# A change to a kernel

A Trainium2 kernel in raw Bass. Each change is traced through the code before it is run; then its result is given, and at the end why.

## The inputs

The reference program's inputs, by name, type and shape:

~~~text
L0_attn_u: float32 [2, 2048, 128]
L0_attn_in_proj_w: float32 [642, 128]
L0_attn_conv_w: float32 [384, 4]
L0_attn_conv_b: float32 [384]
L0_attn_conv_w_bw: float32 [384, 4]
L0_attn_conv_b_bw: float32 [384]
L0_attn_dt_bias: float32 [2]
L0_attn_dt_bias_bw: float32 [2]
L0_attn_A_log: float32 [2]
L0_attn_A_b_log: float32 [2]
L0_attn_D: float32 [2]
L0_attn_D_b: float32 [2]
L0_attn_norm_w: float32 [256]
L0_attn_out_proj_w: float32 [128, 256]
L0_ffn_gate_w: float32 [8, 128]
L0_ffn_gate_b: float32 [8]
L0_ffn_expert_bias: float32 [8]
L0_ffn_w1: float32 [8, 128, 512]
L0_ffn_b1: float32 [8, 512]
L0_ffn_w2: float32 [8, 512, 128]
L0_ffn_b2: float32 [8, 128]
L0_c: float32 [2, 128]
L0_wmod: float32 [128, 768]
~~~

## The kernel

This version passes the check below. Parts that the changes do not touch are left out, as marked.

~~~python
from contextlib import ExitStack
import numpy as np
import concourse.bass as bass
from concourse import mybir
F32 = mybir.dt.float32
BF16 = mybir.dt.bfloat16
ALU = mybir.AluOpType
ACT = mybir.ActivationFunctionType
AX_X = mybir.AxisListType.X
P = 128
B, L, DM = 2, 2048, 128
NH, HD, NS = 2, 128, 64
DI = NH * HD
KC = 4
HALO = KC - 1
NE, FF = 8, 512
EPS = 1e-5
TPB = L // P
BT = 4
BLK = BT * P
NBLK = TPB // BT
NG = 3
STEPS = 2 * NBLK
CHUNKS = STEPS * BT
NDT = NH
ZW = DI + NDT
FC = FF // P
MASKED = -30000.0
NTOK = B * L
REGION_BITS = 13
REGION = 1 << REGION_BITS
assert REGION >= NTOK + 2 * P
NSLOT = NTOK // P + NE - 1
ROW = 2 * DM + 4
W1C = FF + FC
RR = 6
RW = 4
# ... lines 38 to 44 stand in the diff
    return (b, 1, NBLK - 1 - s) if s < NBLK else (b, 0, s - NBLK)
def chunk_of(Q):
    b, q = divmod(Q, CHUNKS)
    return (b, 1, TPB - 1 - q) if q < TPB else (b, 0, q - TPB)
def proj_at(S):
    b, s = divmod(S, STEPS)
    if s < 2:
        return NBLK * b + s + 2
    if s >= 6 and b + 1 < B:
        return NBLK * (b + 1) + s - 6
    return None
def gate_at(S):
    return 1 if S == 0 else proj_at(S - 1)
def out_at(S, lag):
    b, s = divmod(S - lag, STEPS)
    if S < lag:
        return None
# ... lines 62 to 67 stand in the diff
    for g in (2, 0, 1):
        yield ("raw", 0, g)
# ... lines 70 to 74 left out
    for m in (0, 1):
        yield ("z", 0, m)
# ... lines 77 to 120 stand in the diff
    USE[_key] = len(USE)
def build(nc, u, w_xbc, w_zdt, conv_w, conv_b, dt_bias, a_log, d_skip, norm_w, w_out, gate_w, gate_b,
          w1, w2, b2, c_t, wmod, out):
    ctx = ExitStack()
    with ctx:
        def sb(name, shape, dt=F32):
            return ctx.enter_context(nc.sbuf_tensor(name, shape, dt))
        def sem(name):
            return ctx.enter_context(nc.semaphore(name))
        bank = [ctx.enter_context(nc.psum_tensor(f"bank{i}", [P, 512], F32)) for i in range(8)]
# ... lines 131 to 134 left out
        cw = sb("cw", [P, 2, NG, KC])
# ... lines 136 to 147 left out
        row = sb("row", [P, B, 4, DM])
        ident = sb("ident", [P, P])
        identb = sb("identb", [P, P], BF16)
        incl = sb("incl", [P, 2, P])
        strict = sb("strict", [P, 2, P])
# ... lines 153 to 159 stand in the diff
        pcol = sb("pcol", [P, 1])
        mhalf = sb("mhalf", [P, 2 * TPB])
        pick = sb("pick", [3 * NH * TPB, TPB, P], BF16)
        rank8 = sb("rank8", [P, NE])
        region0 = sb("region0", [P, NE])
# ... lines 165 to 171 stand in the diff
        zs = sb("zs", [P, (NBLK + 1) * BT, DI])
        yzb = sb("yzb", [P, (NBLK + 1) * BT, DI])
# ... lines 174 to 199 left out
        prod = sb("prod", [P, BLK])
        cx = sb("cx", [P, 2, NH, BLK])
# ... lines 202 to 208 stand in the diff
        es = sb("es", [P, 2, NH, P])
        ms = sb("ms", [P, 2, NH, P])
# ... lines 211 to 215 left out
        yT = sb("yT", [P, BT, DI])
        h2c = xn
        rows = sb("rows", [P, RB * BT, ROW])
        ROWS = rows[:, :, :].rearrange("p k c -> p (k c)")
        b2r = ROWS[0:B2K, 0:NE * DM].rearrange("p (e c) -> p e c", e=NE)
# ... lines 221 to 223 left out
        mv2 = sb("mv2", [P, 2, BT, 2])
        ve2 = sb("ve2", [P, BT])
        rs2 = sb("rs2", [P, 2, BT])
        lg = sb("lg", [P, BT, NE])
        mx = sb("mx", [P, 2, BT])
        hot = sb("hot", [P, 2, BT, NE])
        pos = sb("pos", [P, BT, NE])
        posf = sb("posf", [P, BT])
        cand = sb("cand", [P, BT, NE])
        s_mod = sem("s_mod")
        s_x = [sem(f"s_x{i}") for i in range(2 * B)]
# ... lines 235 to 240 stand in the diff
        s_ab = sem("s_ab")
# ... lines 242 to 250 left out
        s_full = [sem(f"s_full{k}") for k in range(2)]
        s_free = [sem(f"s_free{k}") for k in range(2)]
# ... lines 253 to 257 left out
        s_zt = sem("s_zt")
# ... lines 259 to 267 left out
        s_tap0 = sem("s_tap0")
        s_tap = sem("s_tap")
# ... lines 270 to 272 left out
        s_tapb = sem("s_tapb")
# ... lines 274 to 279 left out
        s_sg = sem("s_sg")
# ... lines 281 to 285 left out
        s_yz = sem("s_yz")
# ... lines 287 to 294 left out
        s_rs2 = sem("s_rs2")
        s_xn2 = sem("s_xn2")
        s_h2a = sem("s_h2a")
        s_h2 = sem("s_h2")
# ... lines 299 to 302 left out
        s_scat = [sem(f"s_scat{i}") for i in range(RB)]
# ... lines 304 to 319 left out
        s_gd = sem("s_gd")
# ... lines 321 to 323 left out
        at = [0]
# ... lines 325 to 330 stand in the diff
        ntile = over(NE)
        cum = over(NE)
        coef = over(NE)
        slot_i = over(NSLOT)
        behind = over(2 * NE * NSLOT).rearrange("p (k e s) -> p k e s", k=2, e=NE)
        slot_v = over(2 * NSLOT).rearrange("p (k s) -> p k s", k=2)
# ... lines 337 to 344 stand in the diff
        flag = over(2).rearrange("p (a c) -> p a c", a=2)
        gsel = over(2 * DM).rearrange("p (a c) -> p a c", a=2)
# ... lines 347 to 352 left out
        def hold(eng, signal, value):
            eng.wait_ge(signal, value)
# ... lines 355 to 363 left out
        def side(u):
            return bank[6 + u % 2]
        def at_raw(b, k):
            return HALO + (k + (POSR - NBLK) * b) * BLK
# ... lines 368 to 373 left out
        def wait_free(eng, u):
            eng.wait_ge(s_free[u % 2], u // 2 + 1)
# ... lines 376 to 379 left out
        LASTG = B * NBLK - 1
# ... lines 381 to 384 left out
        def _(sp_):
# ... lines 386 to 395 left out
            for dst, src in (
# ... lines 397 to 400 left out
                (gbias[:, :, :], gate_b.partition_broadcast(P)),
            ):
# ... lines 403 to 410 stand in the diff
                return sp_.value_load(slot_r[0:1, 0, s:s + 1], min_val=0, max_val=SPARE)
            def load_w1(s, first):
                if s >= RW:
                    sp_.wait_ge(s_hra, s - RW + 1)
                    sp_.wait_ge(s_hrb, s - RW + 1)
# ... lines 416 to 436 left out
        def _(pool):
            n = [0]
            def link(ins):
                n[0] += 1
                ins.then_inc(s_const, 1)
                hold(pool, s_const, n[0])
# ... lines 443 to 450 left out
            def reciprocal_deviation(A):
                hold(pool, s_mv, A + 1)
                pool.tensor_scalar(ve[:, :], mv[:, :, 1], EPS, 1.0, ALU.add, ALU.mult).then_inc(s_ve, 1)
                hold(pool, s_ve, A + 1)
                pool.tensor_tensor(rstd[:, :], ve[:, :], mhalf[:, 0:BT], ALU.pow).then_inc(s_rstd, 1)
# ... lines 456 to 494 left out
            def raw_bc_there(S):
                b, d, blk = step_of(S)
# ... lines 497 to 507 left out
            const(pool.iota(pcol[:, :], pattern=[[0, 1]], base=0, channel_multiplier=1,
# ... lines 509 to 527 stand in the diff
            def norms(b, d, t0, t1, squares):
                hold(pool, s_sq, squares)
                nrn[0] += 1
                pool.tensor_scalar(rt[:, t0:t1], ssq[:, b, d, t0:t1], 0.25 / DI, EPS, ALU.mult,
                                   ALU.add).then_inc(s_rt, 1)
                hold(pool, s_rt, nrn[0])
                pool.tensor_tensor(rn[:, b, d, t0:t1], rt[:, t0:t1], mhalf[:, 0:t1 - t0], ALU.pow).then_inc(s_rn, 1)
            def forward_norms(g):
                b, i = divmod(g, NBLK)
                norms(b, 0, BT * i, BT * i + BT, CHUNKS * b + TPB + BT * (i + 1))
            def second_deviation(g):
                a = g % 2
                hold(pool, s_mv2, g + 1)
                pool.tensor_scalar(ve2[:, :], mv2[:, a, :, 1], EPS, 1.0, ALU.add, ALU.mult).then_inc(s_ve2, 1)
                hold(pool, s_ve2, g + 1)
# ... lines 543 to 560 stand in the diff
                    k = (g % RB) * BT + j
# ... lines 562 to 568 stand in the diff
                pool.tensor_tensor(b2r[:, :, :], b2r[:, :, :], b2p[:, :, :], ALU.subtract).then_inc(s_b2, 1)
                hold(pool, s_b2, 3)
                pool.tensor_copy(b2p[32:64, :, :], b2r[32:64, :, :]).then_inc(s_b2, 1)
                pool.tensor_copy(b2p[64:96, :, :], b2r[64:96, :, :]).then_inc(s_b2, 1)
                hold(pool, s_b2, 5)
                pool.tensor_tensor(b2r[64:96, :, :], b2r[64:96, :, :], b2p[64:96, :, :], ALU.subtract).then_inc(s_b2, 1)
                hold(pool, s_b2, 6)
                pool.tensor_copy(b2p[64:96, :, :], b2r[64:96, :, :]).then_inc(s_b2, 1)
# ... lines 577 to 618 stand in the diff
                      allow_small_or_imprecise_dtypes=True).then_inc(s_tab, 1)
            pool.iota(slot_i, pattern=[[1, NSLOT]], base=0, channel_multiplier=0,
# ... lines 621 to 643 left out
        def _(act):
# ... lines 645 to 655 left out
            def keep_raw(A, g):
                b, i = divmod(A, NBLK)
                u = USE["raw", A, g]
                c0 = at_raw(b, NBLK - 1 - i)
                wait_full(act, u)
                act.activation(raw[:, g, c0:c0 + BLK], side(u)[:, :], ACT.Copy).then_inc(s_free[u % 2], 1)
            def tanh_z(A, m):
                u = USE["z", A, m]
                k = 2 * A + m
                wait_full(act, u)
                if k >= 1:
                    wait_free(act, USE["z", (k - 1) // 2, (k - 1) % 2])
                act.activation(zt[:, :], side(u)[:, :], ACT.Tanh, scale=0.5).then_inc(s_zt, 1)
# ... lines 669 to 681 left out
            def tap0_bc(S):
                b, d, k = step_of(S)
                wait_free(act, USE["raw", NBLK * b + NBLK - 1 - k, 2])
                if S >= 1:
                    act.wait_ge(s_bc, S)
                act.activation(accb[:, :], raw[:, NH, at_raw(b, k):at_raw(b, k) + BLK], ACT.Identity,
                               bias=cb[:, d, NH:NG], scale=cw[:, d, NH, KC - 1:KC]).then_inc(s_tap0b, 1)
# ... lines 689 to 696 left out
            def tanh_bc(S):
                if S >= 2:
                    act.wait_ge(s_sg, BT * (S - 1))
                act.wait_ge(s_tapb, HALO * (S + 1))
                act.activation(bc[:, S % 2, :], accb[:, :], ACT.Tanh).then_inc(s_thb, 1)
            def tanh_x(S, g):
                if S >= 2:
                    act.wait_ge(s_sg, BT * (S - 1))
                act.wait_ge(s_tap, HALO * (NH * S + g + 1))
                act.activation(cx[:, S % 2, g, :], bank[1][:, :], ACT.Tanh).then_inc(s_th, 1)
            def two_c(S):
                act.wait_ge(s_bc, S + 1)
                if S >= 2:
                    act.wait_ge(s_m, BT * (S - 1))
                act.activation(cc[0:NS, S % 2, :], bc[NS:2 * NS, S % 2, :], ACT.Copy)
                act.activation(cc[NS:2 * NS, S % 2, :], bc[NS:2 * NS, S % 2, :], ACT.Copy).then_inc(s_cc, 1)
# ... lines 713 to 733 left out
            def squares(Q):
                b, d, t = chunk_of(Q)
                act.wait_ge(s_yz, Q + 1)
                if Q >= 1:
                    act.wait_ge(s_sq, Q)
                act.activation(junk[:, :], gated(Q), ACT.Square, accum_out=ssq[:, b, d, t:t + 1]).then_inc(s_sq, 1)
            def forward(g):
                b, i = divmod(g, NBLK)
                act.wait_ge(s_rn, b * (NBLK + 1) + i + 2)
                for j in range(BT):
                    last = act.activation(yzf[:, g % 2, j, :], yzf[:, g % 2, j, :], ACT.Copy,
                                          scale=rn[:, b, 0, BT * i + j:BT * i + j + 1])
                last.then_inc(s_y1, 1)
# ... lines 747 to 788 left out
            two_c(0)
            tap0_bc(1)
# ... lines 791 to 851 stand in the diff
                act.wait_ge(s_eT, s + 1)
                if s >= 2:
                    act.wait_ge(s_h1, s - 1)
                act.activation(hTs[:, s % 2, :], bank[s % 2][:, 0:P], ACT.Copy).then_inc(s_eTc, 1)
# ... lines 856 to 872 left out
        def _(pe):
# ... lines 874 to 910 left out
            def project(A, g):
                u = USE["raw", A, g]
                take(pe, u)
                wait_free(pe, USE["xT", A])
                pe.matmul(side(u)[:, :], wx[:, g * P:(g + 1) * P], hT[:, NBLK - 1 - A % NBLK, :],
                          start=True, stop=True).then_inc(s_full[u % 2], 1)
# ... lines 917 to 924 left out
            def prepare(Q):
                b, d, t = chunk_of(Q)
                S, j = divmod(Q, BT)
                c0 = (t % BT) * P
                tx, sg = bank[0], bank[2 + Q % 2]
# ... lines 930 to 938 left out
                pe.transpose(tx[:, DI:DI + NS], bc[0:NS, S % 2, c0:c0 + P], ident[0:NS, 0:NS]).then_inc(s_tx, 1)
# ... lines 940 to 943 left out
                pe.matmul(sg[:, DI + P:DI + 2 * P], pick[:, t, :], eparts[:, b, d, :], start=True, stop=True)
                pe.matmul(sg[:, 0:DI], identb[:, :], negm[:, d, :, :].rearrange("p h i -> p (h i)"),
# ... lines 946 to 952 stand in the diff
                b, d, t = chunk_of(Q)
# ... lines 954 to 972 left out
                pe.matmul(ys[:, 0:DI], cs[:, Q % 2, :], st[:, Q % 2, :], start=False, stop=True,
                          skip_group_check=True).then_inc(s_ys, 1)
# ... lines 975 to 994 left out
            def h2_turn(g):
# ... lines 996 to 1001 left out
            def logits(g):
                u = USE["lg", g]
                take(pe, u)
                wait_free(pe, USE["h2", g])
                for j in range(BT):
                    last = pe.matmul(side(u)[:, j * NE:(j + 1) * NE], h2c[:, j, :], gw[:, :], start=True, stop=True)
                last.then_inc(s_full[u % 2], 1)
            def ranks(g):
                u = USE["rk", g]
                take(pe, u)
# ... lines 1012 to 1019 stand in the diff
                last = pe.matmul(bank[0][:, m * B:(m + 1) * B], wm[:, m * DM:(m + 1) * DM], csil[:, :], start=True, stop=True)
# ... lines 1021 to 1042 left out
            pe.wait_ge(s_scaled, 1)
            prepare(0)
# ... lines 1045 to 1097 stand in the diff
                pe.wait_ge(s_rb[s % RR], 16 * (s // RR + 1))
                if s >= 2:
                    pe.wait_ge(s_eTc, s - 1)
                pe.transpose(bank[s % 2][:, 0:P], rr[:, s % RR, 0:DM], ident[:, :]).then_inc(s_eT, 1)
            def hidden(s):
                pe.wait_ge(s_eTc, s + 1)
                pe.wait_ge(s_w1[s % RW], 16 * (s // RW + 1))
                for f in range(FC):
# ... lines 1106 to 1109 left out
                    c0 = (f % 2) * P
# ... lines 1111 to 1140 left out
        def _(dve):
# ... lines 1142 to 1193 left out
            def link(ins):
                cnt[0] += 1
                ins.then_inc(s_dve, 1)
                dve.wait_ge(s_dve, cnt[0])
# ... lines 1198 to 1236 left out
            def cut_starts(b):
# ... lines 1238 to 1245 left out
                dve.tensor_copy(ep[0:W, :], esplit[0:W, 0, :])
# ... lines 1247 to 1264 stand in the diff
                                         in1=bank[1][:, :], op0=ALU.add, op1=ALU.mult).then_inc(s_gx, 1)
            def gate_bc(S):
                dve.wait_ge(s_thb, S + 1)
                dve.scalar_tensor_tensor(out=bc[:, S % 2, :], in0=bc[:, S % 2, :], scalar=1.0, in1=accb[:, :],
                                         op0=ALU.add, op1=ALU.mult).then_inc(s_bc, 1)
            def mix(Q):
                b, d, t = chunk_of(Q)
                sg = bank[2 + Q % 2]
                c0 = (t % BT) * P
# ... lines 1274 to 1296 left out
            def gate_y(Q):
# ... lines 1298 to 1301 left out
                if d == 0 and j == 0:
                    g = NBLK * b + S % STEPS - NBLK
# ... lines 1304 to 1309 stand in the diff
                b, i = divmod(g, NBLK)
# ... lines 1311 to 1318 left out
            def residual(g):
# ... lines 1320 to 1322 left out
                if g >= RB:
                    dve.wait_ge(s_scat[g % RB], 64 * (g // RB))
                dve.tensor_tensor(rows[:, r:r + BT, DM:2 * DM], side(u)[:, :].rearrange("p (j c) -> p j c", j=BT),
                                  xs[:, BT * g:BT * g + BT, :], ALU.add).then_inc(s_free[u % 2], 1)
# ... lines 1327 to 1332 stand in the diff
                    dve.wait_ge(s_st2, BT * g + j + 1)
                    last = dve.bn_aggr(mv2[:, a, j, :], st2[:, j, :])
                last.then_inc(s_mv2, 1)
            def second_norm(g):
                b, a, r = g // NBLK, g % 2, (g % RB) * BT
                dve.wait_ge(s_rs2, g + 1)
# ... lines 1339 to 1342 left out
                last.then_inc(s_xn2, 1)
# ... lines 1344 to 1350 stand in the diff
            def choose(g):
# ... lines 1352 to 1368 left out
            def place(g):
                a, r = g % 2, (g % RB) * BT
                u = USE["rk", g]
                V = BT * NE
# ... lines 1373 to 1388 stand in the diff
            def gates_of_rows():
# ... lines 1390 to 1392 left out
                g2 = row[:, :, 0:4:3, :]
# ... lines 1394 to 1451 left out
            for h in range(NH):
                for b in range(B):
# ... lines 1454 to 1477 stand in the diff
                    dve.wait_ge(s_b2, 10)
                    dve.wait_ge(s_gate, 1)
                    dve.memset(rows[:, :, 2 * DM:], 0.0).then_inc(s_tail, 1)
# ... lines 1481 to 1519 stand in the diff
            place(LASTG)
            phase_end(dve)
            nt = [0]
            def tab(ins):
                nt[0] += 1
# ... lines 1525 to 1533 stand in the diff
            tab(dve.tensor_reduce(ntile, tiles_gt, AX_X, ALU.add))
            dve.tensor_scalar(coef, ntile, -float(P), float(REGION), ALU.mult, ALU.add)
            tab(dve.tensor_copy(cum[:, 0:1], ntile[:, 0:1]))
            dve.tensor_copy(padi, padf).then_inc(s_padi, 1)
# ... lines 1538 to 1626 left out
~~~

## The check

Each version is built for the chip and then run in the instruction-level simulator with its race detector on. The run must end, and the outputs must be finite and agree with the reference within bounds. A version can fail by a data race, a semaphore race, a deadlock, NaN or inf, wrong values, a read of memory that it has not written, or a refusal by the build. The simulator fills memory that was never written with NaN and refuses most reads of bytes that still belong to an earlier tile.

## Change 1, to the kernel above

~~~diff
--- before.py
+++ after.py
@@ -38,7 +38,9 @@
 B2K = 96
 NSTEP = B * STEPS
 NCH = B * CHUNKS
-RB = 2
+RB = 3
+LA = 3
+TAILG = B * NBLK - 2
 POSR = 2 * NBLK - 2
 def step_of(S):
     b, s = divmod(S, STEPS)
@@ -62,6 +64,9 @@
     if s > NBLK:
         return NBLK * b + s - NBLK - 1
     return NBLK * b - 1 if s == 0 and b >= 1 else None
+TURN_AT = {(2, 3): 0, (3, 1): 1, (3, 3): 2, (4, 1): 3}
+NORM_AT = {(2, 2): 0, (3, 0): 1, (3, 2): 2, (4, 0): 3}
+STAT_AT = {(2, 1): 0, (2, 3): 1, (3, 1): 2, (3, 3): 3}
 def side_order():
     for A in (0, 1):
         yield ("xT", A)
@@ -77,44 +82,42 @@
     yield ("pfx", 0)
     yield ("erow", 0)
     for S in range(NSTEP):
-        A, A1, g, g1 = proj_at(S), gate_at(S), out_at(S, 0), out_at(S, 1)
+        A, A1, g, g1, g2 = proj_at(S), gate_at(S), out_at(S, 0), out_at(S, 1), out_at(S, 2)
         b, s = divmod(S, STEPS)
         nxt = b + 1 if b + 1 < B else None
         for j in range(BT):
             if A is not None and j == 0:
+                yield ("raw", A, 0)
+                yield ("raw", A, 1)
+            if g2 is not None and j == 0:
+                yield ("lg", g2)
+            if A is not None and j == 1:
                 yield ("raw", A, 2)
-                yield ("raw", A, 0)
-            if A is not None and j == 1:
-                yield ("raw", A, 1)
-            if g1 is not None and j == 1:
-                yield ("h2", g1)
-            if A1 is not None and j == 1:
-                yield ("z", A1, 0)
             if g is not None and j == 2:
                 yield ("yT", g, 0)
                 yield ("yT", g, 1)
-            if g1 is not None and j == 2:
-                yield ("lg", g1)
+            if A1 is not None and j == 2:
+                yield ("z", A1, 0)
+            if g2 is not None and j == 2:
+                yield ("rk", g2)
             if g is not None and j == 3:
                 yield ("o", g)
-            if g1 is not None and j == 3:
-                yield ("rk", g1)
             if A1 is not None and j == 3:
                 yield ("z", A1, 1)
+            if g1 is not None and j == 3:
+                yield ("h2", g1)
             if nxt is not None:
-                if s in (2, 3) and j == 2:
-                    yield ("xT", NBLK * nxt + 2 * (s - 2))
-                if s in (3, 4) and j == 0:
-                    yield ("xT", NBLK * nxt + 2 * (s - 3) + 1)
-                if s == 4 and j == 1:
+                if (s, j) in TURN_AT:
+                    yield ("xT", NBLK * nxt + TURN_AT[s, j])
+                if (s, j) == (4, 2):
                     yield ("dt", nxt)
-                if s == 5 and j == 3:
+                if (s, j) == (6, 0):
                     yield ("pfx", nxt)
-                if s == 6 and j == 2:
+                if (s, j) == (6, 2):
                     yield ("erow", nxt)
     last = B * NBLK - 1
-    for key in (("h2", last - 1), ("yT", last, 0), ("yT", last, 1), ("lg", last - 1), ("o", last), ("rk", last - 1),
-                ("h2", last), ("lg", last), ("rk", last)):
+    for key in (("lg", last - 2), ("yT", last, 0), ("yT", last, 1), ("rk", last - 2), ("h2", last - 1), ("o", last),
+                ("lg", last - 1), ("rk", last - 1), ("h2", last), ("lg", last), ("rk", last)):
         yield key
 USE = {}
 for _key in side_order():
@@ -153,7 +156,6 @@
         negm = sb("negm", [P, 2, NH, P], BF16)
         ones = sb("ones", [P, P])
         skip = sb("skip", [P, 2 * NH, P])
-        w2s = sb("w2s", [P, NE, FC, DM])
         b2p = sb("b2p", [B2K, NE, DM], BF16)
         b2one = sb("b2one", [B2K, P], BF16)
         padrow = sb("padrow", [P, ROW])
@@ -165,7 +167,7 @@
         xs = sb("xs", [P, B * TPB, DM])
         ids = sb("ids", [P, B * TPB])
         count = sb("count", [P, NE])
-        nextrow = sb("nextrow", [P, 2, BT, NE])
+        nextrow = sb("nextrow", [P, 2, NE])
         RAWW = HALO + POSR * BLK + HALO
         RAW = sb("raw", [P, NG * RAWW])
         raw = RAW[:, :].rearrange("p (g c) -> p g c", g=NG)
@@ -202,7 +204,7 @@
         bc = sb("bc", [P, 2, BLK])
         cc = sb("cc", [P, 2, BLK])
         cs = sb("cs", [P, 2, P])
-        lseg = sb("lseg", [P, 2, NH, P])
+        lseg = sb("lseg", [P, LA, NH, P])
         TM = 2
         xt = sb("xt", [P, TM, DI])
         bs = sb("bs", [P, TM, NH, NH, NS])
@@ -235,6 +237,7 @@
         s_win = sem("s_win")
         s_small = sem("s_small")
         s_wf = sem("s_wf")
+        s_b2in = sem("s_b2in")
         s_const = sem("s_const")
         s_fill0 = sem("s_fill0")
         s_csil = sem("s_csil")
@@ -325,6 +328,8 @@
         def over(n):
             at[0] += n
             return RAW[:, at[0] - n:at[0]]
+        w2s = over(NE * FC * DM).rearrange("p (e f c) -> p e f c", e=NE, f=FC)
+        ZS = zs[:, :, :].rearrange("p t c -> p (t c)")
         NM = NTOK // P
         tiles_gt = over(NE * NM).rearrange("p (e m) -> p e m", e=NE)
         m128 = over(NM)
@@ -337,8 +342,8 @@
         slot_r = over(2 * NSLOT).bitcast(mybir.dt.int32).rearrange("p (k s) -> p k s", k=2)
         padf = over(NE)
         padi = over(NE).bitcast(mybir.dt.int32)
-        rr = over(RR * ROW).rearrange("p (a c) -> p a c", a=RR)
-        w1b = over(RW * W1C).rearrange("p (a c) -> p a c", a=RW)
+        rr = ZS[:, 0:RR * ROW].rearrange("p (a c) -> p a c", a=RR)
+        w1b = ZS[:, RR * ROW:RR * ROW + RW * W1C].rearrange("p (a c) -> p a c", a=RW)
         gdiff = over(DM)
         hTs = over(2 * P).rearrange("p (a c) -> p a c", a=2)
         hr = over(2 * FF).rearrange("p (a c) -> p a c", a=2)
@@ -403,8 +408,10 @@
                 sp_.dma_start(dst, src).then_inc(s_small, 16)
             load_x(3)
             load_x(2)
-            for dst, src in ((w2s[:, :, :, :], w2), (b2r, b2.partition_broadcast(B2K))):
-                sp_.dma_start(dst, src).then_inc(s_wf, 16)
+            sp_.dma_start(b2r, b2.partition_broadcast(B2K)).then_inc(s_b2in, 16)
+            sp_.wait_ge(s_tap, HALO * NH * NSTEP)
+            sp_.wait_ge(s_tapb, HALO * NSTEP)
+            sp_.dma_start(w2s[:, :, :, :], w2).then_inc(s_wf, 16)
             sp_.wait_ge(s_phase, 4)
             sp_.wait_ge(s_tabv, 1)
             def first_row(s):
@@ -509,19 +516,19 @@
                             allow_small_or_imprecise_dtypes=True))
             const(pool.iota(region0[:, :], pattern=[[REGION, NE]], base=0, channel_multiplier=0,
                             allow_small_or_imprecise_dtypes=True))
-            link(pool.iota(nextrow[:, 0, 0, :], pattern=[[REGION, NE]], base=0, channel_multiplier=0,
+            link(pool.iota(nextrow[:, 0, :], pattern=[[REGION, NE]], base=0, channel_multiplier=0,
                            allow_small_or_imprecise_dtypes=True))
             assert n[0] == NCONST, n[0]
             hold_dma(pool, s_fill0, NFILL0)
             pool.dma_start(routed[SPARE:SPARE + P, :], padrow[:, :]).then_inc(s_pad, 16)
             def decay_rows(Q):
                 b, d, t = chunk_of(Q)
-                if Q % CHUNKS < 2:
+                if Q % CHUNKS == 0:
                     hold(pool, s_a, b + 1)
-                if Q >= 2:
-                    hold(pool, s_sg, Q - 1)
+                if Q >= LA:
+                    hold(pool, s_sg, Q - LA + 1)
                 for h in range(NH):
-                    last = pool.tensor_scalar(lseg[:, Q % 2, h, :], strict[:, d, :],
+                    last = pool.tensor_scalar(lseg[:, Q % LA, h, :], strict[:, d, :],
                                               av[:, b, col(d, h, t)], 1.0, ALU.mult, ALU.mult)
                 last.then_inc(s_L, 1)
             nrn = [0]
@@ -543,18 +550,31 @@
                 if g >= 2:
                     hold(pool, s_xn2, g - 1)
                 pool.tensor_tensor(rs2[:, a, :], ve2[:, :], mhalf[:, 0:BT], ALU.pow).then_inc(s_rs2, 1)
+            def second_norm(g):
+                b, a, r = g // NBLK, g % 2, (g % RB) * BT
+                hold(pool, s_rs2, g + 1)
+                for j in range(BT):
+                    last = pool.tensor_scalar(rows[:, r + j, 0:DM], rows[:, r + j, DM:2 * DM], mv2[:, a, j, 0:1],
+                                              rs2[:, a, j:j + 1], ALU.subtract, ALU.mult)
+                last.then_inc(s_xn2, 1)
+                hold(pool, s_xn2, g + 1)
+                pool.tensor_tensor(rows[:, r:r + BT, 0:DM], rows[:, r:r + BT, 0:DM],
+                                   row[:, b, 2, :].unsqueeze(1).broadcast_to([P, BT, DM]), ALU.mult).then_inc(s_h2a, 1)
             def shift(g):
-                b = g // NBLK
-                sl = slice((g % RB) * BT, (g % RB) * BT + BT)
+                b, r = g // NBLK, (g % RB) * BT
                 hold(pool, s_h2a, g + 1)
-                pool.tensor_tensor(rows[:, sl, 0:DM], rows[:, sl, 0:DM],
+                pool.tensor_tensor(rows[:, r:r + BT, 0:DM], rows[:, r:r + BT, 0:DM],
                                    row[:, b, 1, :].unsqueeze(1).broadcast_to([P, BT, DM]), ALU.add).then_inc(s_h2, 1)
+            def numbers(g):
+                r = (g % RB) * BT
                 hold(pool, s_tail, 1)
-                pool.tensor_copy(rows[:, sl, 2 * DM:2 * DM + 1].rearrange("p j c -> p (j c)"),
+                if g >= RB:
+                    hold(pool, s_scat[g % RB], 64 * (g // RB))
+                pool.tensor_copy(rows[:, r:r + BT, 2 * DM:2 * DM + 1].rearrange("p j c -> p (j c)"),
                                  ids[:, BT * g:BT * g + BT]).then_inc(s_id, 1)
                 hold(pool, s_id, g + 1)
+            def scatter(g):
                 hold(pool, s_h2, g + 1)
-            def scatter(g):
                 wait_free(pool, USE["o", g])
                 hold_dma(pool, s_pos, g + 1)
                 for j in range(BT):
@@ -562,7 +582,7 @@
                     pool.indirect_dma_start(routed[:, :], bass.IndirectOffsetOnAxis(ap=rowat[:, k, :].bitcast(mybir.dt.uint32), axis=0),
                                             rows[:, k, :], None).then_inc(s_scat[g % RB], 16)
             def cut_b2():
-                hold(pool, s_wf, 32)
+                hold(pool, s_b2in, 16)
                 pool.memset(b2one[:, :], 0.0).then_inc(s_b2, 1)
                 pool.tensor_copy(b2p[:, :, :], b2r[:, :, :]).then_inc(s_b2, 1)
                 hold(pool, s_b2, 2)
@@ -577,42 +597,48 @@
                 for k in range(3):
                     pool.memset(b2one[32 * k:32 * k + 1, :], 1.0).then_inc(s_b2, 1)
                 hold(pool, s_b2, 10)
-            decay_rows(0)
-            decay_rows(1)
+            for Q in range(LA):
+                decay_rows(Q)
             raw_bc_there(1)
             taps_bc(1, 2)
+            taps_bc(1, 1)
             for Q in range(NCH):
                 S, j = divmod(Q, BT)
                 b, s = divmod(S, STEPS)
-                if Q + 2 < NCH:
-                    decay_rows(Q + 2)
-                if j == 0 and out_at(S, 0) is not None:
-                    forward_norms(out_at(S, 0))
+                g, g1, g2 = out_at(S, 0), out_at(S, 1), out_at(S, 2)
+                nxt = b + 1 if b + 1 < B else None
+                if j == 0 and g is not None:
+                    forward_norms(g)
+                if Q + LA < NCH:
+                    decay_rows(Q + LA)
                 if j == 0 and S + 1 < NSTEP:
-                    taps_bc(S + 1, 1)
-                if j == 1 and S + 1 < NSTEP:
                     taps_bc(S + 1, 0)
-                if j == 3 and S + 2 < NSTEP:
+                if s == NBLK and j == 1:
+                    norms(b, 1, 0, TPB, CHUNKS * b + TPB)
+                if nxt is not None and (s, j) in NORM_AT:
+                    reciprocal_deviation(NBLK * nxt + NORM_AT[s, j])
+                if j == 1 and g1 is not None:
+                    second_deviation(g1)
+                    second_norm(g1)
+                if j == 2 and g1 is not None:
+                    shift(g1)
+                    numbers(g1)
+                if j == 2 and S + 2 < NSTEP:
                     raw_bc_there(S + 2)
                     taps_bc(S + 2, 2)
-                if s == NBLK and j == 1:
-                    norms(b, 1, 0, TPB, CHUNKS * b + TPB)
-                if s in (2, 3) and b + 1 < B and j in (0, 2):
-                    reciprocal_deviation(NBLK * (b + 1) + 2 * (s - 2) + j // 2)
-                if j == 3 and out_at(S, 0) is not None:
-                    second_deviation(out_at(S, 0))
-                if j == 0 and out_at(S, 1) is not None:
-                    shift(out_at(S, 1))
-                if j == 0 and out_at(S, 2) is not None:
-                    scatter(out_at(S, 2))
+                if j == 3 and S + 2 < NSTEP:
+                    taps_bc(S + 2, 1)
+                if j == 3 and g2 is not None:
+                    scatter(g2)
                 if S == 3 and j == 2:
                     cut_b2()
+            second_deviation(LASTG - 1)
+            forward_norms(LASTG)
+            numbers(LASTG - 1)
             scatter(LASTG - 2)
-            shift(LASTG - 1)
-            forward_norms(LASTG)
             second_deviation(LASTG)
+            numbers(LASTG)
             scatter(LASTG - 1)
-            shift(LASTG)
             scatter(LASTG)
             phase_end(pool)
             pool.iota(m128, pattern=[[P, NM]], base=0, channel_multiplier=0,
@@ -791,61 +817,71 @@
             tap0_x(1, 0)
             tokens_major(0)
             decays(0)
+            def conv_first(S, j):
+                if S == 0 and j == 1:
+                    tanh_x(1, 0)
+                    tanh_bc(1)
+                    tap0_x(1, 1)
+                elif S == 0 and j == 2:
+                    tanh_x(1, 1)
+                    two_c(1)
+                    tap0_bc(2)
+                    tap0_x(2, 0)
+                elif j == 1:
+                    if S + 1 < NSTEP:
+                        tanh_x(S + 1, 1)
+                        tanh_bc(S + 1)
+                    if S + 2 < NSTEP:
+                        tap0_x(S + 2, 0)
+                elif j == 2:
+                    if S + 1 < NSTEP:
+                        two_c(S + 1)
+                    if S + 2 < NSTEP:
+                        tap0_bc(S + 2)
+                elif j == 3 and S + 2 < NSTEP:
+                    tanh_x(S + 2, 0)
+                    tap0_x(S + 2, 1)
             for Q in range(NCH):
                 S, j = divmod(Q, BT)
                 b, s = divmod(S, STEPS)
                 A, A1, g, g1 = proj_at(S), gate_at(S), out_at(S, 0), out_at(S, 1)
                 nxt = b + 1 if b + 1 < B else None
+                if Q >= 1:
+                    squares(Q - 1)
                 if Q + 1 < NCH:
                     tokens_major(Q + 1)
                     decays(Q + 1)
-                if Q >= 1:
-                    squares(Q - 1)
-                if S + 1 < NSTEP:
-                    if j == 0:
-                        tanh_x(S + 1, 0)
-                    if j == 1:
-                        tap0_x(S + 1, 1)
-                    if j == 2:
-                        tanh_bc(S + 1)
-                        tanh_x(S + 1, 1)
-                        two_c(S + 1)
+                conv_first(S, j)
+                if g is not None and j == 0:
+                    forward(g)
                 if A is not None and j == 0:
+                    keep_raw(A, 0)
+                    keep_raw(A, 1)
+                if A is not None and j == 1:
                     keep_raw(A, 2)
-                    keep_raw(A, 0)
-                if S + 2 < NSTEP and j == 2:
-                    tap0_bc(S + 2)
-                if S + 2 < NSTEP and j == 3:
-                    tap0_x(S + 2, 0)
-                if g is not None and j == 1:
-                    forward(g)
-                if A is not None and j == 1:
-                    keep_raw(A, 1)
-                if g1 is not None and j == 1:
-                    second_T(g1)
-                if A1 is not None and j == 1:
-                    tanh_z(A1, 0)
                 if g is not None and j == 2:
                     out_T(g, 0)
                     out_T(g, 1)
+                if A1 is not None and j == 2:
+                    tanh_z(A1, 0)
                 if A1 is not None and j == 3:
                     tanh_z(A1, 1)
+                if g1 is not None and j == 3:
+                    second_T(g1)
                 if nxt is not None:
-                    if s in (2, 3) and j == 2:
-                        modulate(NBLK * nxt + 2 * (s - 2))
-                    if s in (3, 4) and j == 0:
-                        modulate(NBLK * nxt + 2 * (s - 3) + 1)
-                    if s == 4 and j == 3:
+                    if (s, j) in TURN_AT:
+                        modulate(NBLK * nxt + TURN_AT[s, j])
+                    if (s, j) == (5, 0):
                         softplus_exp(nxt)
-                    if s == 5 and j == 1:
+                    if (s, j) == (5, 2):
                         softplus_log(nxt)
-                    if s == 5 and j == 3:
+                    if (s, j) == (6, 0):
                         decay_tables(nxt)
             squares(NCH - 1)
-            second_T(LASTG - 1)
             forward(LASTG)
             out_T(LASTG, 0)
             out_T(LASTG, 1)
+            second_T(LASTG - 1)
             second_T(LASTG)
             phase_end(act)
             def rows_T(s):
@@ -946,7 +982,7 @@
                           start=True, stop=False, skip_group_check=True)
                 pe.wait_ge(s_L, Q + 1)
                 for h in range(NH):
-                    last = pe.matmul(sg[:, h * P:(h + 1) * P], lseg[:, Q % 2, h, :], incl[:, d, :],
+                    last = pe.matmul(sg[:, h * P:(h + 1) * P], lseg[:, Q % LA, h, :], incl[:, d, :],
                                      start=False, stop=True, skip_group_check=True)
                 last.then_inc(s_sg, 1)
             def scan(Q):
@@ -1012,8 +1048,16 @@
                 pe.wait_ge(s_hot, g + 1)
                 V = BT * NE
                 hv = hot[:, g % 2].rearrange("p j e -> p (j e)")
-                pe.matmul(side(u)[:, 0:V], strict[:, 1, :], hv, start=True, stop=True)
-                pe.matmul(side(u)[:, V:2 * V], ones[:, :], hv, start=True, stop=True).then_inc(s_full[u % 2], 1)
+                sums_of = side(u)[:, 0:V].rearrange("p (j e) -> p j e", j=BT)
+                pe.matmul(side(u)[:, 0:V], strict[:, 1, :], hv, start=True, stop=False, skip_group_check=True)
+                for j in range(BT - 1):
+                    pe.matmul(sums_of[:, j + 1:BT, :], ones[:, :],
+                              hot[:, g % 2, j, :].unsqueeze(1).broadcast_to([P, BT - 1 - j, NE]),
+                              start=False, stop=(j == BT - 2), skip_group_check=True)
+                for j in range(BT):
+                    last = pe.matmul(side(u)[:, V:V + NE], ones[:, :], hot[:, g % 2, j, :], start=(j == 0),
+                                     stop=(j == BT - 1), skip_group_check=True)
+                last.then_inc(s_full[u % 2], 1)
             pe.wait_ge(s_csbc, 1)
             pe.wait_ge(s_mod, 32)
             for m in range(2):
@@ -1045,53 +1089,53 @@
             for Q in range(NCH):
                 S, j = divmod(Q, BT)
                 b, s = divmod(S, STEPS)
-                A, A1, g, g1 = proj_at(S), gate_at(S), out_at(S, 0), out_at(S, 1)
+                A, A1, g, g1, g2 = proj_at(S), gate_at(S), out_at(S, 0), out_at(S, 1), out_at(S, 2)
                 nxt = b + 1 if b + 1 < B else None
                 if Q + 1 < NCH:
                     prepare(Q + 1)
                 scan(Q)
                 if A is not None and j == 0:
+                    project(A, 0)
+                    project(A, 1)
+                if g2 is not None and j == 0:
+                    logits(g2)
+                if A is not None and j == 1:
                     project(A, 2)
-                    project(A, 0)
-                if A is not None and j == 1:
-                    project(A, 1)
-                if g1 is not None and j == 1:
-                    h2_turn(g1)
-                if A1 is not None and j == 1:
-                    project_z(A1, 0)
                 if g is not None and j == 2:
                     y_turn(g, 0)
                     y_turn(g, 1)
-                if g1 is not None and j == 2:
-                    logits(g1)
+                if A1 is not None and j == 2:
+                    project_z(A1, 0)
+                if g2 is not None and j == 2:
+                    ranks(g2)
                 if g is not None and j == 3:
                     out_proj(g)
-                if g1 is not None and j == 3:
-                    ranks(g1)
                 if A1 is not None and j == 3:
                     project_z(A1, 1)
+                if g1 is not None and j == 3:
+                    h2_turn(g1)
                 if nxt is not None:
-                    if s in (2, 3) and j == 2:
-                        turn(NBLK * nxt + 2 * (s - 2))
-                    if s in (3, 4) and j == 0:
-                        turn(NBLK * nxt + 2 * (s - 3) + 1)
-                    if s == 4 and j == 1:
+                    if (s, j) in TURN_AT:
+                        turn(NBLK * nxt + TURN_AT[s, j])
+                    if (s, j) == (4, 2):
                         step_sizes(nxt)
-                    if s == 5 and j == 3:
+                    if (s, j) == (6, 0):
                         sums(nxt)
-                    if s == 6 and j == 2:
+                    if (s, j) == (6, 2):
                         start_rows(nxt)
-            h2_turn(LASTG - 1)
+            logits(LASTG - 2)
             y_turn(LASTG, 0)
             y_turn(LASTG, 1)
+            ranks(LASTG - 2)
+            h2_turn(LASTG - 1)
+            out_proj(LASTG)
             logits(LASTG - 1)
-            out_proj(LASTG)
             ranks(LASTG - 1)
             h2_turn(LASTG)
             logits(LASTG)
             ranks(LASTG)
             phase_end(pe)
-            pe.wait_ge(s_wf, 32)
+            pe.wait_ge(s_wf, 16)
             pe.wait_ge(s_b2, 10)
             pe.wait_ge(s_tabv, 1)
             def turn_rows(s):
@@ -1247,18 +1291,20 @@
                 dve.tensor_copy(ep[W:2 * W, :], esplit[W:2 * W, 1, :])
                 split(dve.tensor_tensor(er[:, :], er[:, :], esplit[:, 1, :], ALU.subtract))
                 dve.tensor_copy(ep[2 * W:3 * W, :], er[2 * W:3 * W, :]).then_inc(s_eparts, 1)
-            def taps_x(S, g):
+            def tap_x(S, g, k):
                 b, d, blk = step_of(S)
                 X = NH * S + g
+                c0 = at_raw(b, blk) + (k - HALO) * (1 - 2 * d)
+                if k == HALO - 1:
+                    dve.wait_ge(s_tap0, X + 1)
+                else:
+                    dve.wait_ge(s_tap, HALO * X + HALO - 1 - k)
+                dve.scalar_tensor_tensor(out=bank[1][:, :], in0=raw[:, g, c0:c0 + BLK],
+                                         scalar=cw[:, d, g, k:k + 1], in1=bank[1][:, :],
+                                         op0=ALU.mult, op1=ALU.add).then_inc(s_tap, 1)
+            def taps_x(S, g):
                 for k in (2, 1, 0):
-                    c0 = at_raw(b, blk) + (k - HALO) * (1 - 2 * d)
-                    if k == HALO - 1:
-                        dve.wait_ge(s_tap0, X + 1)
-                    else:
-                        dve.wait_ge(s_tap, HALO * X + HALO - 1 - k)
-                    dve.scalar_tensor_tensor(out=bank[1][:, :], in0=raw[:, g, c0:c0 + BLK],
-                                             scalar=cw[:, d, g, k:k + 1], in1=bank[1][:, :],
-                                             op0=ALU.mult, op1=ALU.add).then_inc(s_tap, 1)
+                    tap_x(S, g, k)
             def gate_x(S, g):
                 dve.wait_ge(s_th, NH * S + g + 1)
                 dve.scalar_tensor_tensor(out=cx[:, S % 2, g, :], in0=cx[:, S % 2, g, :], scalar=1.0,
@@ -1304,6 +1350,10 @@
                     if g >= 2:
                         wait_free(dve, USE["yT", g - 2, 0])
                         wait_free(dve, USE["yT", g - 2, 1])
+                if d == 1 and j == 0:
+                    A = NBLK * b + S % STEPS
+                    wait_free(dve, USE["z", A, 0])
+                    wait_free(dve, USE["z", A, 1])
                 dst = yzb[:, at_yzb(b, t), :] if d else yzf[:, S % 2, t % BT, :]
                 dve.tensor_tensor(dst, bank[4 + Q % 2][:, 0:DI], zs[:, at_zs(b, t), :], ALU.mult).then_inc(s_yz, 1)
             def both(g):
@@ -1327,6 +1377,8 @@
                 wait_free(dve, u)
                 if g >= 1:
                     dve.wait_ge(s_mv2, g)
+                if g >= 2:
+                    dve.wait_ge(s_xn2, g - 1)
                 for j in range(BT):
                     dve.bn_stats(st2[:, j, :], rows[:, r + j, DM:2 * DM]).then_inc(s_st2, 1)
                 for j in range(BT):
@@ -1344,7 +1396,10 @@
                 dve.wait_ge(s_xn2, g + 1)
                 dve.tensor_tensor(rows[:, r:r + BT, 0:DM], rows[:, r:r + BT, 0:DM],
                                   row[:, b, 2, :].unsqueeze(1).broadcast_to([P, BT, DM]), ALU.mult).then_inc(s_h2a, 1)
-            NR = 6 + BT
+                dve.wait_ge(s_h2a, g + 1)
+                dve.tensor_tensor(rows[:, r:r + BT, 0:DM], rows[:, r:r + BT, 0:DM],
+                                  row[:, b, 1, :].unsqueeze(1).broadcast_to([P, BT, DM]), ALU.add).then_inc(s_h2, 1)
+            NR = 7
             def step(g, ins, n):
                 ins.then_inc(s_rt_dve, 1)
                 dve.wait_ge(s_rt_dve, NR * g + n)
@@ -1373,16 +1428,12 @@
                 wait_full(dve, u)
                 dve.wait_ge(s_hot, g + 1)
                 rank = side(u)[:, 0:V].rearrange("p (j e) -> p j e", j=BT)
-                total = side(u)[:, V:2 * V].rearrange("p (j e) -> p j e", j=BT)
-                for j in range(BT - 1):
-                    step(g, dve.tensor_tensor(nextrow[:, a, j + 1, :], total[:, j, :], nextrow[:, a, j, :], ALU.add),
-                         5 + j)
-                step(g, dve.tensor_tensor(nextrow[:, 1 - a, 0, :], total[:, BT - 1, :], nextrow[:, a, BT - 1, :],
-                                          ALU.add), 4 + BT)
-                dve.tensor_tensor(pos[:, :, :], rank, nextrow[:, a, :, :], ALU.add).then_inc(s_free[u % 2], 1)
+                step(g, dve.tensor_tensor(nextrow[:, 1 - a, :], side(u)[:, V:V + NE], nextrow[:, a, :], ALU.add), 5)
+                dve.tensor_tensor(pos[:, :, :], rank, nextrow[:, a, :].unsqueeze(1).broadcast_to([P, BT, NE]),
+                                  ALU.add).then_inc(s_free[u % 2], 1)
                 wait_free(dve, u)
-                step(g, dve.tensor_tensor(pos[:, :, :], pos[:, :, :], hot[:, a, :, :], ALU.mult), 5 + BT)
-                step(g, dve.tensor_reduce(posf[:, :], pos[:, :, :], AX_X, ALU.add), 6 + BT)
+                step(g, dve.tensor_tensor(pos[:, :, :], pos[:, :, :], hot[:, a, :, :], ALU.mult), 6)
+                step(g, dve.tensor_reduce(posf[:, :], pos[:, :, :], AX_X, ALU.add), 7)
                 if g >= RB:
                     dve.wait_ge(s_scat[g % RB], 64 * (g // RB))
                 dve.tensor_copy(rowat[:, r:r + BT, :].rearrange("p j c -> p (j c)"), posf[:, :]).then_inc(s_pos, 1)
@@ -1454,24 +1505,48 @@
                     last = dve.tensor_scalar(won[:, b, h, :], wo[:, h, :], nw[:, h:h + 1], 0.5, ALU.mult, ALU.mult)
             last.then_inc(s_scaled, 1)
             mix(0)
+            def conv_a(S, j):
+                if S == 0:
+                    if j == 0:
+                        tap_x(1, 0, 2)
+                    else:
+                        gate_x(*((1, 0), (1, 1), (2, 0))[j - 1])
+                elif j < 2:
+                    if S + 1 < NSTEP:
+                        if j == 0:
+                            tap_x(S + 1, 1, 2)
+                        else:
+                            gate_x(S + 1, 1)
+                elif S + 2 < NSTEP:
+                    if j == 2:
+                        tap_x(S + 2, 0, 2)
+                    else:
+                        gate_x(S + 2, 0)
+            def conv_b(S, j):
+                if S == 0 and j == 0:
+                    tap_x(1, 0, 1)
+                    tap_x(1, 0, 0)
+                elif S == 0 and j in (1, 2):
+                    taps_x(j, 2 - j)
+                elif j == 0 and S + 1 < NSTEP:
+                    tap_x(S + 1, 1, 1)
+                    tap_x(S + 1, 1, 0)
+                elif j == 2 and S + 2 < NSTEP:
+                    tap_x(S + 2, 0, 1)
+                    tap_x(S + 2, 0, 0)
+                if j == 1 and S + 1 < NSTEP:
+                    gate_bc(S + 1)
             for Q in range(NCH):
                 S, j = divmod(Q, BT)
                 b, s = divmod(S, STEPS)
-                A, A1, g, g1 = proj_at(S), gate_at(S), out_at(S, 0), out_at(S, 1)
+                A1, g, g1, g2 = gate_at(S), out_at(S, 0), out_at(S, 1), out_at(S, 2)
                 nxt = b + 1 if b + 1 < B else None
-                if S + 1 < NSTEP and j == 0:
-                    taps_x(S + 1, 0)
-                if S + 1 < NSTEP and j == 1:
-                    gate_x(S + 1, 0)
                 if Q + 1 < NCH:
                     mix(Q + 1)
+                conv_a(S, j)
                 carry(Q)
-                if S + 1 < NSTEP and j == 2:
-                    gate_bc(S + 1)
-                    gate_x(S + 1, 1)
                 gate_y(Q)
-                if S + 1 < NSTEP and j == 1:
-                    taps_x(S + 1, 1)
+                conv_b(S, j)
                 if S == 1 and j == 3:
                     gates_of_rows()
                 if S == 4 and j == 3:
@@ -1481,39 +1556,39 @@
                 if S == STEPS and j == 2:
                     p0 = at_raw(1, 0)
                     dve.memset(raw[:, :, p0 - HALO:p0], 0.0).then_inc(s_halo, 1)
-                if g1 is not None and j == 0:
-                    second_norm(g1)
+                if g2 is not None and j == 0:
+                    choose(g2)
                 if g is not None and j == 1:
                     both(g)
-                if A1 is not None and j == 1:
+                if A1 is not None and j == 2:
                     gate_z(A1, 0)
-                if g1 is not None and j == 2:
-                    choose(g1)
+                if g2 is not None and j == 2:
+                    place(g2)
                 if g is not None and j == 3:
                     residual(g)
-                if g1 is not None and j == 3:
-                    place(g1)
                 if A1 is not None and j == 3:
                     gate_z(A1, 1)
                 if nxt is not None:
-                    if s in (2, 3) and j in (0, 2):
-                        stats(NBLK * nxt + 2 * (s - 2) + j // 2)
-                    if s in (2, 3) and j in (1, 3):
-                        normed(NBLK * nxt + 2 * (s - 2) + j // 2)
-                    if s == 4 and j == 2:
+                    if (s, j) in STAT_AT:
+                        stats(NBLK * nxt + STAT_AT[s, j])
+                    if (s, j) in NORM_AT:
+                        normed(NBLK * nxt + NORM_AT[s, j])
+                    if (s, j) == (4, 3):
                         softplus_arg(nxt)
-                    if s == 5 and j == 0:
+                    if (s, j) == (5, 1):
                         softplus_one(nxt)
-                    if s == 5 and j == 2:
+                    if (s, j) == (5, 3):
                         softplus_end(nxt)
-                    if s == 6 and j == 1:
+                    if (s, j) == (6, 1):
                         decay_copies(nxt)
-                    if s == 6 and j == 2:
+                    if (s, j) == (6, 3):
                         cut_starts(nxt)
+            choose(LASTG - 2)
+            both(LASTG)
             second_norm(LASTG - 1)
-            both(LASTG)
+            place(LASTG - 2)
+            residual(LASTG)
             choose(LASTG - 1)
-            residual(LASTG)
             place(LASTG - 1)
             second_norm(LASTG)
             choose(LASTG)
@@ -1525,9 +1600,9 @@
                 ins.then_inc(s_tab, 1)
                 dve.wait_ge(s_tab, 2 + nt[0])
             dve.wait_ge(s_tab, 2)
-            dve.tensor_tensor(count[:, :], nextrow[:, 0, 0, :], region0[:, :], ALU.subtract).then_inc(s_gd, 1)
+            dve.tensor_tensor(count[:, :], nextrow[:, 0, :], region0[:, :], ALU.subtract).then_inc(s_gd, 1)
             dve.wait_ge(s_gd, 1)
-            dve.tensor_scalar(padf, nextrow[:, 0, 0, :], pcol[:, 0:1], None, ALU.add)
+            dve.tensor_scalar(padf, nextrow[:, 0, :], pcol[:, 0:1], None, ALU.add)
             for e in range(NE):
                 last = dve.tensor_scalar(tiles_gt[:, e, :], m128, count[:, e:e + 1], None, ALU.is_lt)
             tab(last)
~~~

### Trace

Step 1. Hunks in order.
- Constants: RB 2→3; LA and TAILG added.
- `TURN_AT`, `NORM_AT`, `STAT_AT` and `side_order` re-time banks 6/7.
- Buffers: `w2s` leaves its own SBUF for RAW; `nextrow` shrinks; `lseg` gets LA slots; `rr` and `w1b` move to `zs`; `s_b2in` is new.
- SP: `w2` is loaded after the taps.
- Pool: `decay_rows`, `second_norm`, `shift`, `numbers`, `scatter` and the loop change.
- ScalarE: `conv_first`, `squares` and `forward` move.
- PE: `ranks` accumulates in PSUM; loop and tail are reordered.
- DVE: `tap_x`, `gate_y` waits, `residual` wait, `second_norm` plus shift, `place`, `conv_a`, `conv_b`, loop and tail.

Step 2. Side banks. NBLK=4, STEPS=8. g runs 0,1,2,3 at S=5..8, 4,5,6 at S=13..15, and 7 in the tail; g1 and g2 trail by one and two steps. Per chunk the generator yields raw0, raw1, lg / raw2 / yT, yT, z0, rk / o, z1, h2, then turns, dt, pfx, erow. The PE loop issues exactly that order. The tail is lg5, yT7, yT7, rk5, h2(6), o7, lg6, rk6, h2(7), lg7, rk7 in both. `USE` matches the issue order.

Step 3. Can a bank wait close a cycle? At S=8, j=2: z0 follows yT1, rk follows z0, and o needs z0 freed by `gate_z` at j=2. z1 needs rk freed by `place(1)`, also j=2; h2 needs o freed by `residual(3)`, which precedes `gate_z(A1, 1)` on DVE. At S=6, h2(0) needs erow, freed by `cut_starts` at (6,3) after `residual(1)`; PE has issued `out_proj(1)` before `h2_turn(0)`. In the tail o7 needs rk5 freed: `place(LASTG - 2)` stands before `residual(LASTG)`. h2(6) needs `s_h2` 7 from DVE `second_norm(6)`, which needs `s_rs2` 7, first in Pool's tail. h2(7) needs lg6 freed by `choose(6)` and `second_norm(7)` after `place(6)`, whose rk6 is issued earlier. No cycle.

Step 4. Convolution, first trips. S=0: DVE taps (1,0) at j=0; ScalarE j=1 does `tanh_x(1, 0)`, `tanh_bc(1)`, then `tap0_x(1, 1)`, which follows DVE `gate_x(1, 0)` in `conv_a` j=1. `taps_x(1, 1)` and `gate_bc(1)` close j=1; j=2 has `tanh_x(1, 1)`, `two_c(1)`, `tap0_x(2, 0)`; j=3 has `tanh_x(2, 0)`, needing `s_sg` 4, given by `prepare(3)` at PE Q=2. Pool supplies (1,2), (1,1) before the loop and (1,0) at Q=0, so `s_tapb` reaches 6.
Middle S=6: `tap0_x(8, 0)` at j=1 reads raw(4,0), kept at j=0; `tap0_bc(8)` at j=2 reads raw(4,2), kept at j=1. Last: x for S=15 is started by `conv_first` at S=13; half 1 ends at S=14, j=1.
`cx[S%2]` is rewritten at j=3 of the same step, under `act.wait_ge(s_sg, BT * (S - 1))`; called with S+2 this demands 4S+4, all preparations of S. That closes the early overwrite.

Step 5. Raw ring. keep_raw(6) at S=8 takes position 3, last used by S=7, whose convolution ended during S=6. keep_raw(7) takes position 2 at S=9. The halo memset at S=8 precedes forward S=12. No printed line waits on `s_halo`.

Step 6. `lseg`: slot Q%3 waits for `s_sg` Q-2, meaning `prepare(Q-3)` is complete. `s_a` is checked at Q=0 and Q=32; later calls follow on the same queue.

Step 7. Pool norms. `forward_norms(0)` wants 20 squares; ScalarE at Q=20 does `squares(19)` first, then `forward(0)` wanting `s_rn` 2. Pool had issued decay_rows(21) at Q=18, so `prepare(21)` is not starved. For g=3 the count is 5, for g=4 it is 7, both reached. `NORM_AT` follows `STAT_AT` by one chunk and precedes `TURN_AT`.

Step 8. Rows. `second_norm` on Pool covers g=0..5, DVE 6 and 7, both raising `s_xn2`, `s_h2a`, `s_h2`. Can a DVE increment stand in for Pool's sixth `s_h2`? DVE passes `choose(5)` first, needing logits(5), issued after `h2_turn(5)`, which needs the sixth. Pool itself holds `s_xn2` 6 and `s_h2a` 6 before shift(5). Not ambiguous.
`mv2[a]` is rewritten at residual(g), now behind `dve.wait_ge(s_xn2, g - 1)`. Pool's reads of `rows` and `mv2` follow `s_mv2`; `row[:, b, 2, :]` was finished by DVE far earlier in the order leading to that semaphore.

Step 9. RB=3. residual(3) wants `s_scat[0]` 64, from scatter(0) at S=7, j=3, itself needing place(0) at S=7, j=2. residual(6) wants 128 after scatter(3); residual(7) wants `s_scat[1]` 128 from scatter(4) at S=15. `numbers` uses the same threshold. Final counts are 192, 192, 128, unequal; the line awaiting all scatters at the phase end is left out. `b2r` takes 1024 words of the 3120 in ROWS and is dead before residual(0), by the `s_b2` 10 wait at S=4.

Step 10. `ranks`. The first matmul with start covers 32 columns; three ones-matmuls add tile j to tiles j+1..3, shapes [3,8], [2,8], [1,8] on both sides. The total group then starts in the same bank. By the Trainium skill's PSUM page, `first_mm` clears bits but not data, and the rank group has ended, so its values remain. j=1..3 add to columns V..V+8, whose bits j=0 set. At most one PSUM tensor input per DVE op. `place` uses steps 5, 6, 7 after choose's four (their lines are partly left out), matching NR=7. nextrow alternates; g=7 writes index 0, which the table code reads. `.unsqueeze(1).broadcast_to` is a repeated source, legal as a free-dimension step of 0.

Step 11. `w2s` in RAW. 4096 words at offset 0. `s_tap` 96 and `s_tapb` 48 are the totals 3·2·16 and 3·16; each tap chain follows its tap0 read, and tap0 follows keep_raw. So no raw reader or writer outlives those waits. Other `over` pieces start above 4096; the printed ones total 6909 of 9234 words, and 347 to 352 are left out. `rr`+`w1b` need 3624 of `zs`'s 5120 words. `rr` is loaded behind `s_phase` 4; load_w1's call sites are left out. `s_wf` is now 16 on PE, one DMA; `s_b2in` 16, one DMA.

Step 12. `gate_y` waits: S=1 needs z of A=1, gated at S=0, j=2 and 3; S=8 needs A=4, gated at S=7. `xn` doubles as `h2c`: in the loop normed runs at S=2..4 only, second_T from S=6 on; logits(g-1) precedes h2_turn(g) on PE. hT[0] is rewritten at (4,1), after z of A=3 at S=2.

Step 13. Weighing. No printed line leads to a fault. The riskiest new access is the `w2` DMA over RAW, closed by `sp_.wait_ge(s_tap, HALO * NH * NSTEP)` with its `s_tapb` twin. What remains open is the unseen final wait on three uneven `s_scat` counts. The forecast is that the check will be met.

Verdict before the run: it passes the check (chance of passing: 75 in 100).

### Result

The version passed the check. It also gave the right result on a Trainium2 chip.

## Why change 1 passed

A near version failed with a data race:

~~~text
RaceCondition: Single-core race (core 0)
READ(zs) without proper synchronization with prior op WRITE(zs) which is DVE instruction #163, but this READ is only synchronized with DVE instructions through #162.
Prior Instruction I-8556 : DVE TensorScalarPtr wait:S[s_zt]>=4 out=[dt.float32@zs_set+2560:[[5120, 128], [1, 512]]] in=[dt.float32@zt_set:[[512, 128], [1, 512]], 1, dt.float32@bank7_set:[[512, 128], [1, 512]]] op0=AluOpType.add reverse0=False op1=AluOpType.mult reverse1=False apply_transpose=False is_tensor_scalar_addr=False is_scalar_tensor_tensor=True is_tensor_tensor_scan=False negate_second_output=False  update:S[s_free1]++1
[cut]
~~~

From that version to this one:

~~~diff
--- before.py
+++ after.py
@@ -1351,4 +1351,8 @@
                         wait_free(dve, USE["yT", g - 2, 0])
                         wait_free(dve, USE["yT", g - 2, 1])
+                if d == 1 and j == 0:
+                    A = NBLK * b + S % STEPS
+                    wait_free(dve, USE["z", A, 0])
+                    wait_free(dve, USE["z", A, 1])
                 dst = yzb[:, at_yzb(b, t), :] if d else yzf[:, S % 2, t % BT, :]
                 dve.tensor_tensor(dst, bank[4 + Q % 2][:, 0:DI], zs[:, at_zs(b, t), :], ALU.mult).then_inc(s_yz, 1)
~~~

The place where this most easily breaks is `gate_y` at S=1, j=0. It reads `zs`, which DVE's own `gate_z(1, 1)` wrote at S=0, j=3. The code and the message decide the case, and the Trainium skill agrees: DVE queue order does not make a same-engine read-after-write safe, so a semaphore wait is needed.

The near version lacks `wait_free(dve, USE["z", A, 0])` and `wait_free(dve, USE["z", A, 1])`. Its message names a DVE write of `zs` with `S[s_zt]>=4`. That is k=3, hence A=1, m=1, and it raises `s_free1`. The reader is synchronized only through #162, one short of #163. The message does not print the reader; it is likely `gate_y` of S=1. The second of the added waits looks for that same `s_free1` increment.

The old kernel had no such wait in `gate_y`. What likely protected it is `taps_x(S + 1, 0)` at j=0, before `gate_y`. Its k=1 tap waits on `s_tap` from its own k=2 tap, which is queued behind `gate_z`. The change leaves one tap in `conv_a` at j=0, waiting only on `s_tap0`, and moves the self-waiting taps to `conv_b`, after `gate_y`. The waits inside `mix` and `carry` are left out, but the message shows they did not cover #163.

The trace in hindsight. The forecast was right. Step 12 came nearest: it recounts the gating of A=1 at S=0, j=2 and 3, and of A=4 at S=7, correctly, but checks only that the `gate_y` waits can be met. It does not say that they order DVE's own `zs` write before its read, nor that the move of the self-waiting taps to after `gate_y` made them necessary. Step 13 ranks the `w2` DMA as the riskiest access instead; that DMA is indeed closed by `s_tap` 96 and `s_tapb` 48. The result settles step 9's doubt about the unseen wait on 192, 192 and 128, and step 11's left-out `over` pieces and `load_w1` calls. Step 10 rested partly on left-out `choose` lines.

To carry over. When DVE work that waits on its own semaphore is moved or split, list each later DVE read of an earlier DVE write that this wait had covered in passing, and check that a wait or an explicit drain still covers it.
